# A change to a kernel

A Trainium2 kernel in raw Bass. Each change is traced through the code before it is run; then its result is given, and at the end why.

## The inputs

From the reference program:

~~~python
kernel_name = 'mk_gnn_preln_d1_gnn_r8_6ca9d3'
_drawn_inputs = setup_inputs
def setup_inputs(seed: int=0):
    np.random.seed(seed)
    _w = jnp.asarray
    def _rec_inputs():
        import jax
        import jax.numpy as jnp
        _gk = jax.random.key(seed)
        x = -0.000202 + 1 * jax.random.normal(jax.random.fold_in(_gk, 1), (12500, 64), jnp.float32)
        src = jax.random.randint(jax.random.fold_in(_gk, 2), (200000,), 0, 12500, jnp.int32)
        dst = jnp.minimum((12500 * jax.random.uniform(jax.random.fold_in(_gk, 3), (200000,)) ** 2.0).astype(jnp.int32), 99999)
        _o = jnp.argsort(dst, stable=True)
        src = src[_o]
        dst = dst[_o]
        edge_attr_32 = 0.000196303 + 1.00016 * jax.random.normal(jax.random.fold_in(_gk, 11), (200000, 32), jnp.float32)
        return (x, src, dst, edge_attr_32)
    x, src, dst, edge_attr_32 = _rec_inputs()
    def _L0_gnn_setup():
        import jax, jax.numpy as jnp
        import numpy as np
        N, D, E, ED, L = (12500, 64, 100000, 32, 5)
        LN_EPS = 1e-05
        def _leaky(x):
            return jax.nn.leaky_relu(x, negative_slope=0.1)
        key = jax.random.key(seed)
        ks = jax.random.split(key, 16)
        s = 0.05
        return {'x': jax.random.normal(ks[0], (N, D), dtype=jnp.float32), 'edge_index': jax.random.randint(ks[1], (2, E), 0, N, dtype=jnp.int64), 'edge_attr': jax.random.normal(ks[2], (E, ED), dtype=jnp.float32), 'W1': jax.random.normal(ks[3], (L, D, 2 * D), dtype=jnp.float32) * s, 'b1': jnp.zeros((L, 2 * D), dtype=jnp.float32), 'W2': jax.random.normal(ks[4], (L, 2 * D, D), dtype=jnp.float32) * s, 'b2': jnp.zeros((L, D), dtype=jnp.float32), 'We1': jax.random.normal(ks[5], (L, ED, D), dtype=jnp.float32) * s, 'be1': jnp.zeros((L, D), dtype=jnp.float32), 'We2': jax.random.normal(ks[6], (L, D, D), dtype=jnp.float32) * s, 'be2': jnp.zeros((L, D), dtype=jnp.float32), 'res_w': jnp.ones((L,), dtype=jnp.float32), 'dot_scale': jnp.ones((L,), dtype=jnp.float32), 'ln_g': jnp.ones((L, D), dtype=jnp.float32), 'ln_b': jnp.zeros((L, D), dtype=jnp.float32)}
    _L0_gnn_all = _L0_gnn_setup()
    _L0_gnn_in = {k: v for k, v in _L0_gnn_all.items() if k in ('W1', 'b1', 'W2', 'b2', 'We1', 'be1', 'We2', 'be2', 'res_w', 'dot_scale', 'ln_g', 'ln_b')}
    del _L0_gnn_all
    return {'x': x, 'src': src, 'dst': dst, 'edge_attr_32': edge_attr_32, 'L0_gnn_W1': _L0_gnn_in['W1'], 'L0_gnn_b1': _L0_gnn_in['b1'], 'L0_gnn_W2': _L0_gnn_in['W2'], 'L0_gnn_b2': _L0_gnn_in['b2'], 'L0_gnn_We1': _L0_gnn_in['We1'], 'L0_gnn_be1': _L0_gnn_in['be1'], 'L0_gnn_We2': _L0_gnn_in['We2'], 'L0_gnn_be2': _L0_gnn_in['be2'], 'L0_gnn_res_w': _L0_gnn_in['res_w'], 'L0_gnn_dot_scale': _L0_gnn_in['dot_scale'], 'L0_gnn_ln_g': _L0_gnn_in['ln_g'], 'L0_gnn_ln_b': _L0_gnn_in['ln_b']}
def setup_inputs(seed=0):
    import zlib
    import numpy as np
    out = dict(_drawn_inputs(seed))
    spreads = {'L0_gnn_b1': (0.0, 0.1),
     'L0_gnn_b2': (0.0, 0.1),
     'L0_gnn_be1': (0.0, 0.1),
     'L0_gnn_be2': (0.0, 0.1),
     'L0_gnn_res_w': (1.0, 0.2),
     'L0_gnn_dot_scale': (1.0, 0.2),
     'L0_gnn_ln_g': (1.0, 0.2),
     'L0_gnn_ln_b': (0.0, 0.1)}
    factors = {}
    for name, (base, spread) in spreads.items():
        noise = np.random.default_rng([zlib.crc32(name.encode()), seed]).standard_normal(out[name].shape)
        drawn = base * np.exp(spread * noise) if base else spread * noise
        out[name] = jnp.asarray(drawn.astype(out[name].dtype))
    for name, factor in factors.items():
        out[name] = (out[name] * factor).astype(out[name].dtype)
    return out
~~~

## The kernel

This version passes the check below. Parts that the changes do not touch are left out, as marked.

~~~python
from contextlib import ExitStack
import concourse.bass as bass
from concourse import mybir
F32 = mybir.dt.float32
I32 = mybir.dt.int32
ALU = mybir.AluOpType
ACT = mybir.ActivationFunctionType
X = mybir.AxisListType.X
P = 128
TILE = 128
HALF = 512
GROUP = 1024
TPG = GROUP // TILE
TPH = HALF // TILE
# ... lines 15 to 17 left out
WIN = 80
SUB = 4
TN = 448
ROWS = TN // SUB
PIECE = TN // 2
PSUB = 2
# ... lines 24 to 32 left out
SPILL_AT = 6
WMAX = 360
REC = 34
# ... lines 36 to 54 left out
def build(nc, a, N, D, E, ED, L):
    NT, NPAD, NG = sizes(N, E)
    NHALF = NPAD // 2
    NPAIR = NT // 2
    H = 2 * D
    FW = NPAD // TN
    NC = NG * TPG
    EPT = SUBS * SUB_TILES
    GB0 = EPT * TILE // GROUP
    GR = NG - GB0
    GA = GR + 1
    BUCKETS = FW * SUB
    BG = BUCKETS // TPG
    NB = CHUNKS * BG
    SLOT_ROWS = BUCKETS * 2 * CAP
    SPILL = CHUNKS * SLOT_ROWS
# ... lines 71 to 79 left out
    def a_at(s):
        return a_before(s) if 0 <= s < STEPS and a_before(s + 1) > a_before(s) else None
    def b_at(s):
        return s if 0 <= s < NB else None
    def real(k):
        return k - (k > SPILL_AT)
# ... lines 86 to 109 left out
    h_rows = [nc.dram_tensor(f"h_rows{p}", (NPAD, D), F32, kind="Internal").ap() for p in range(2)]
    slots = nc.dram_tensor("slots", (DUMP + EPT * TILE, REC), F32, kind="Internal").ap()
    slot_attr = nc.dram_tensor("slot_attr", (NB, 2 * ED, HALF), F32, kind="Internal").ap()
    slot_pick = nc.dram_tensor("slot_pick", (NB, ROWS, GROUP), F32, kind="Internal").ap()
    with ExitStack() as ctx:
# ... lines 115 to 118 left out
        def sem(name):
            return ctx.enter_context(nc.semaphore(name))
# ... lines 121 to 146 left out
        ones = sb("ones", [P, P])
        before = sb("before", [P, P])
        ident = sb("ident", [P, P])
        source_row = sb("source_row", [P, ROWS])
# ... lines 151 to 169 left out
        w2s = sb("w2s", [P, P])
        b2s = sb("b2s", [P, D])
        tenth = sb("tenth", [P, 1])
        src = sb("src", [P, RING_SLOTS, TPG], I32)
        far_src = sb("far_src", [P, TPG], I32)
        far_rows = sb("far_rows", [P, TPG * D])
        far_rel = sb("far_rel", [P, TPG])
# ... lines 177 to 182 left out
        h_out = sb("h_out", [ROWS, 2 * SUB * D])
# ... lines 184 to 188 left out
        sizes_of = dict(rows=RING_SLOTS * TPG * D, pick=2 * TPG * WIN, slot_pick=TPG * WMAX, source_pick=2 * GROUP,
                        source_rows=2 * HALF, hidden=4 * HALF, hid_tenth=HALF, slot_e=HALF, msg=2 * HALF)
# ... lines 191 to 195 left out
        def area(name, n=None, skip=0):
            first = first_of[name] + skip
            return arena[:, first:first + (sizes_of[name] - skip if n is None else n)]
# ... lines 199 to 201 left out
        far_pick = area("rows", TPG * TN).rearrange("p (t w) -> p t w", w=TN)
        source_pick = area("source_pick").rearrange("p (v c) -> p v c", v=2)
        source_rows = area("source_rows").rearrange("p (v c) -> p v c", v=2)
        hidden = area("hidden").rearrange("p (k v c) -> p k v c", k=2, v=2)
        hid_tenth = [area("hid_tenth"), late["tenth"]]
        slot_e = area("slot_e")
# ... lines 208 to 211 left out
        edge_dst = area("source_rows", EPT)
# ... lines 213 to 217 left out
        records = area("hidden", 2 * REC_TILES * REC).rearrange("p (u t r) -> p u t r", u=2, r=REC)
        column = area("hid_tenth")
        column_i = area("slot_e").bitcast(I32)
# ... lines 221 to 224 left out
        PAIR = D + REC
        assert RECORD_BUFS * HALF <= TPG * WMAX + HALF
        slot_records = x_packed[:, 0:RECORD_BUFS * HALF].rearrange("p (v t r) -> p v t r", v=RECORD_BUFS, r=D)
        paired = slot_records.rearrange("p v (j side) r -> p v j (side r)", side=2)
        spill_records = spill_msg[:, 0:TPG * REC].rearrange("p (t r) -> p t r", r=REC)
        turned = source_rows
# ... lines 231 to 233 left out
        e_ps, slot_ps, hid_ps, column_ps, tile_ps = banks[0], banks[1], banks[2:4], banks[4], banks[5]
# ... lines 235 to 240 left out
        x_head_landed, start_landed, dst_landed = sem("x_head_landed"), sem("start_landed"), sem("dst_landed")
        edges_landed, chunk_start_landed = sem("edges_landed"), sem("chunk_start_landed")
        planned, plan_product, plan_ready = sem("planned"), sem("plan_product"), sem("plan_ready")
        filled, consts_ready, column_ready, eps_ready, table_ready = (
            sem("filled"), sem("consts_ready"), sem("column_ready"), sem("eps_ready"), sem("table_ready"))
        prep, counted, totalled = sem("prep"), sem("counted"), sem("totalled")
        node_w_landed, ln_landed, edge_w_landed = sem("node_w_landed"), sem("ln_landed"), sem("edge_w_landed")
        scale_ready, w2s_ready = sem("scale_ready"), sem("w2s_ready")
        empty_ready, emptied = sem("empty_ready"), [sem(f"emptied{h}") for h in range(2)]
        hot_ready, rank_ready, rank_taken, rank_past, ranked = (
            sem("hot_ready"), sem("rank_ready"), sem("rank_taken"), sem("rank_past"), sem("ranked"))
        carried, spill_counted, places_ready, edges_placed = (
            sem("carried"), sem("spill_counted"), sem("places_ready"), sem("edges_placed"))
        record_landed = [sem(f"record_landed{v}") for v in range(2)]
        record_filled = sem("record_filled")
        record_sent = [sem(f"record_sent{v}") for v in range(2)]
        slots_landed = [sem(f"slots_landed{v}") for v in range(RECORD_BUFS)]
        rel_taken, turn_ready, turned_out, row_ready, hot_made = (
            sem("rel_taken"), sem("turn_ready"), sem("turned_out"), sem("row_ready"), sem("hot_made"))
        turned_stored = [sem(f"turned_stored{v}") for v in range(2)]
        hot_stored = [sem(f"hot_stored{v}") for v in range(2)]
        src_landed = [sem(f"src_landed{u}") for u in range(RING_SLOTS)]
        rows_landed = [sem(f"rows_landed{u}") for u in range(RING_SLOTS)]
        attr_landed = [sem(f"attr_landed{v}") for v in range(2)]
        slot_attr_landed = [sem(f"slot_attr_landed{v}") for v in range(2)]
        source_pick_landed = [sem(f"source_pick_landed{v}") for v in range(2)]
        source_rows_landed = [sem(f"source_rows_landed{v}") for v in range(2)]
# ... lines 268 to 274 stand in the diff
        spill_landed, spill_turned, spill_attr_ready, spill_ready = (
            sem("spill_landed"), sem("spill_turned"), sem("spill_attr_ready"), sem("spill_ready"))
        spill_picked, spill_msg_ready = sem("spill_picked"), sem("spill_msg_ready")
        far_rows_landed = [sem(f"far_rows_landed{u}") for u in range(4)]
        far_hid_ready, far_hid_biased, far_hid_acted, far_e_ready, far_e_biased = (
            sem("far_hid_ready"), sem("far_hid_biased"), sem("far_hid_acted"), sem("far_e_ready"), sem("far_e_biased"))
        far_rel_ready, far_picked, far_win_ready, far_added = (
            sem("far_rel_ready"), sem("far_picked"), sem("far_win_ready"), sem("far_added"))
        cent_ready, square_ready, var_ready, std_ready, rstd_ready, norm_ready, low_ready, high_ready = (
            sem("cent_ready"), sem("square_ready"), sem("var_ready"), sem("std_ready"),
            sem("rstd_ready"), sem("norm_ready"), sem("low_ready"), sem("high_ready"))
        y_biased, y_ready, y_acted, h_ready, h_biased = (
            sem("y_biased"), sem("y_ready"), sem("y_acted"), sem("h_ready"), sem("h_biased"))
        h_stored, affine_ready, final_ready, packed_moved, x_landed = (
            sem("h_stored"), sem("affine_ready"), sem("final_ready"), sem("packed_moved"), sem("x_landed"))
        passed = {e: sem(f"passed_{e}") for e in ("sp", "pool", "pe", "dve", "act")}
        block = ctx.enter_context(nc.Block())
        ds = bass.ds
        def own_wait(eng, name):
            eng.sem_inc(passed[name], 1)
        def columns(c):
            return slice(0, TN) if c is None else slice(c * PIECE, (c + 1) * PIECE)
        def upto(q, c=None):
            return 2 * (q + 1) if c is None else 2 * q + c + 1
        def upto_side(q, side, c=None):
            return 4 * q + 2 * (side + 1) if c is None else 4 * q + 2 * c + side + 1
        def counts(c):
            return 2 if c is None else 1
# ... lines 303 to 341 left out
        def edge_steps(eng, step, tile_parts):
            def slot(s):
                go = eng.value_load(tile_go[0:1, s:s + 1], min_val=0, max_val=1)
                t = eng.value_load(tile_at[0:1, s:s + 1], min_val=0, max_val=NT - 1)
                place = eng.value_load(place_at[0:1, s:s + 1], min_val=0, max_val=NT - 1)
                return go, t, place
            now = [None]
            for i in range(-2, STEPS):
                s, kind, sub = slot_at(i)
                def part(at):
                    if s is None or not tile_parts:
                        return
                    if sub == 0 and at == "middle":
                        now[0] = slot(s)
                    body = tile_parts.get((kind, sub, at))
                    if body:
                        go, t, place = now[0]
# ... lines 359 to 362 left out
        def loads(eng):
            return (eng.value_load(far_count[0:1, 0:1], min_val=0, max_val=NG * GROUP),
                    eng.value_load(tiles_in_loop[0:1, 0:1], min_val=0, max_val=NT - 1))
        def other_tiles(eng, begin, body, pieces):
            with eng.If(begin < NT - 1):
                with eng.Fori(begin, NT - 1) as place:
                    t = eng.value_load(tile_of[0:1, ds(place, 1)], min_val=0, max_val=NT - 1)
# ... lines 370 to 386 left out
        def sub_values(values, ph):
            first, end = PHASES[ph]
            return values[:, first:end].unsqueeze(1).to_broadcast((P, SUB_TILES, end - first))
        @block.sync
        def _(sp):
            x_tiles = a["x_t"].rearrange("d (t s c) -> s d t c", s=2, c=TN)
            def load_x(begin, end, landed):
                for side in range(2):
                    to = x_packed[side * D:(side + 1) * D, begin * TN:end * TN]
                    sp.dma_start(to.rearrange("d (t c) -> d t c", c=TN),
# ... lines 397 to 399 left out
            sp.dma_start(chunk_start[:, :], a["chunk_starts"].to_broadcast((P, SUBS))).then_inc(chunk_start_landed, 16)
            sp.wait_ge(empty_ready, 2)
            def clear(c):
                to = slots[c * SLOT_ROWS:(c + 1) * SLOT_ROWS, :].rearrange("(p s) r -> p (s r)", p=P)
                sp.dma_start(to, empty).then_inc(emptied[min(c // 2, 1)], 16)
            for c in range(2):
                clear(c)
            to = slots[SPILL:SPILL + GROUP, :].rearrange("(p s) r -> p (s r)", p=P)
            sp.dma_start(to, empty[:, 0:TPG * REC]).then_inc(emptied[0], 16)
# ... lines 409 to 412 left out
            sp.dma_start(start_i[:, :], a["starts"].to_broadcast((P, 2 * NG))).then_inc(start_landed, 16)
            sp.wait_ge(emptied[0], 16 * 3)
            sp.wait_ge(emptied[1], 16 * (CHUNKS - 2))
            own_wait(sp, "sp")
            sp.dma_start(dst_i, a["dst_tiles"]).then_inc(dst_landed, 16)
            sp.wait_ge(edges_placed, 2)
            own_wait(sp, "sp")
# ... lines 420 to 425 left out
            def load_attr(i):
                sp.dma_start(attr[:, i % 2, :], one(a["attr_t"], GB0 + i)).then_inc(attr_landed[i % 2], 16)
            def load_slot_attr(i):
                sp.dma_start(slot_attr_in[:, i % 2, :], one(slot_attr, i)).then_inc(slot_attr_landed[i % 2], 16)
            def load_source_pick(i):
                sp.dma_start(source_pick[0:ROWS, i % 2, :], one(slot_pick, i)).then_inc(source_pick_landed[i % 2], 16)
# ... lines 432 to 439 left out
            def store_h(k, t, place, parity):
                sp.wait_ge(h_biased, upto(k * NT + place))
                for side in range(2):
                    to = h_rows[parity][ds(t * 2 * TN + side * TN, TN), :]
                    sp.dma_start(to.rearrange("(p s) f -> p (s f)", s=SUB),
                                 h_out[:, side * SUB * D:(side + 1) * SUB * D]).then_inc(h_stored, 16)
            def store_h_piece(k, c, parity):
                sp.wait_ge(h_biased, upto(k * NT + NT - 1, c))
                at = (NT - 1) * 2 * TN
                to = h_rows[parity][at:at + 2 * TN, :].rearrange("(side p s) f -> p side (s f)", side=2, s=PSUB)
# ... lines 450 to 461 left out
            def first():
# ... lines 463 to 467 left out
                own_wait(sp, "sp")
# ... lines 469 to 476 left out
                def keep_hot(p):
                    sp.wait_ge(hot_made, 2 * (p + 1))
                    sp.dma_start(slot_pick[p, :, :], source_hot[0:ROWS, p % 2, :]).then_inc(hot_stored[p % 2], 16)
# ... lines 480 to 498 left out
                own_wait(sp, "sp")
# ... lines 500 to 503 left out
            def far_pass(l):
# ... lines 505 to 509 left out
                own_wait(sp, "sp")
            def edges(l, last, parity):
# ... lines 512 to 515 left out
                own_wait(sp, "sp")
# ... lines 517 to 523 left out
                def step(s, part):
                    k, m = a_at(s), b_at(s + 1)
                    if k is not None and (k + RING_SLOTS < GA or not (last or k % RING_SLOTS == SPILL_AT)):
                        if k == SPILL_AT:
                            sp.wait_ge(spill_msg_ready, l + 1)
                        else:
                            sp.wait_ge(msg_ready, l * GR + real(k) + 1)
# ... lines 531 to 533 left out
                    if k is not None and k != SPILL_AT:
                        if real(k) + 2 < GR or not last:
                            sp.wait_ge(hid_ready[0], l * GA + k + 1)
# ... lines 537 to 553 left out
                if not last:
                    sp.wait_ge(added, ADDS * (l + 1) + 1)
                    own_wait(sp, "sp")
# ... lines 557 to 575 left out
        def _(pool):
# ... lines 577 to 602 left out
            def send_records():
                fetch_record(0)
                pool.wait_ge(emptied[0], 16 * 3)
                own_wait(pool, "pool")
                for b in range(RECORDS):
# ... lines 608 to 616 left out
                    own_wait(pool, "pool")
                    for j in range(REC_TILES):
                        if j == REC_TILES // 2 and b + 1 < RECORDS:
                            if b > 0:
                                pool.wait_ge(record_sent[1 - v], 16 * REC_TILES * ((b + 1) // 2))
                                own_wait(pool, "pool")
# ... lines 623 to 628 left out
                own_wait(pool, "pool")
# ... lines 630 to 639 left out
            def far_pass(l, table):
                with pool.Fori(0, NG) as g:
                    pool.wait_ge(far_src_landed, 16 * (l * NG + g + 1))
                    own_wait(pool, "pool")
                    gathers(table, far_src, far_rows, lambda t: far_rows_landed[t % 4])
            def edges(l, last, parity):
                table = h_rows[parity]
                pool.wait_ge(h_stored, 32 * NT * (l + 1))
                own_wait(pool, "pool")
                for i in range(GA):
                    u = i % RING_SLOTS
                    if i == SPILL_AT:
                        pool.wait_ge(spill_ready, 2)
                        if i >= RING_SLOTS:
                            pool.wait_ge(msg_ready, l * GR + real(i - RING_SLOTS) + 1)
# ... lines 655 to 658 left out
                    own_wait(pool, "pool")
                    gathers(table, index, rows[:, u, :], lambda t: rows_landed[u], real_tiles[i])
                pool.wait_ge(plan_ready, 2)
                own_wait(pool, "pool")
# ... lines 663 to 666 left out
        def _(pe):
            def centered(t, to, c=None):
                to = to[:, columns(c)]
# ... lines 670 to 672 left out
            def variance(q, j, to, c=None):
                pe.wait_ge(square_ready, upto(q, c))
                pe.matmul(to[:, columns(c)], spread[:, :], square[:, j, columns(c)], start=True, stop=True
                          ).then_inc(var_ready, counts(c))
            def y_side(q, t, to, side, c=None):
                nodes, ready = ((low, low_ready), (high, high_ready))[side]
                pe.wait_ge(ready, upto(q, c))
                own_wait(pe, "pe")
                pe.matmul(to[:, columns(c)], node_w[0:D, 0:H], nodes(t, c), start=True, stop=True
                          ).then_inc(y_ready, counts(c))
            def y(q, t, to, c=None):
                for side in range(2):
                    y_side(q, t, to[side], side, c)
            def h(q, to, c=None):
                begin, end = columns(c).start, columns(c).stop
                sub = SUB if c is None else PSUB
                n = (end - begin) // sub
                for side in range(2):
                    pe.wait_ge(y_acted, upto_side(q, side, c))
                    for s in range(sub):
                        at = (side * sub + s) * D
                        mm = pe.matmul(to[0:n, at:at + D], y_act[:, side, begin + s * n:begin + (s + 1) * n],
                                       node_w[:, H:H + D], start=True, stop=True)
                mm.then_inc(h_ready, counts(c))
            def rank_edges():
                pe.wait_ge(consts_ready, 5)
                own_wait(pe, "pe")
                so_far, batches = 0, 0
                for ph, (first, end) in enumerate(PHASES):
                    n, wide = end - first, (end - first) * BUCKETS
                    for i in range(SUB_TILES):
                        to = rank_ps[i % 2][:, 0:wide]
# ... lines 705 to 707 left out
                        own_wait(pe, "pe")
                        mm = pe.matmul(to, before[:, :], rank_hot[:, i % 2, 0:wide], start=True, stop=(i == 0))
                        if i > 0:
                            pe.wait_ge(rank_past, so_far + i)
                            mm = pe.matmul(to, ones[:, :], rank_sum[:, 0:wide], start=False, stop=True)
                        mm.then_inc(rank_ready, 1)
                        if i + 1 in RANK_CUTS[ph]:
# ... lines 715 to 717 left out
                            own_wait(pe, "pe")
                            pe.matmul(spill_ps[:, 0:size], before[:, :], over[:, 0:size], start=True, stop=False)
                            pe.matmul(spill_ps[:, 0:size], ones[:, :], carry[:, 0:size], start=False, stop=True
                                      ).then_inc(spill_counted, 1)
                    so_far += SUB_TILES
            def turn_slots():
                pe.wait_ge(column_ready, 5 + 2 * len(PHASES))
                own_wait(pe, "pe")
                def turn(p):
# ... lines 727 to 730 left out
                    for j in range(TPH):
                        mm = pe.transpose(turn_ps[p % 2][0:PAIR, j * TILE:(j + 1) * TILE],
                                          paired[:, v, j, 0:PAIR], ident[:, :])
                    mm.then_inc(turn_ready, 1)
                def turn_spill():
# ... lines 736 to 738 left out
                    own_wait(pe, "pe")
                    for j in range(TPH):
                        for side in range(2):
                            mm = pe.matmul(turn_ps[0][side * D:side * D + REC, j * TILE:(j + 1) * TILE],
                                           spill_records[:, side * TPH + j, :], ident[:, :], start=True, stop=True)
                    mm.then_inc(spill_turned, 1)
                def source_of(p):
                    pe.wait_ge(turned_out, p + 1)
                    for side in range(2):
# ... lines 748 to 750 left out
                        pe.matmul(source_row_ps[side][0:ROWS, :], source_row[at, :], turned[at, p % 2, :],
# ... lines 752 to 758 left out
            def first():
# ... lines 760 to 763 left out
                def step(t, j, head, norm, mlp, rows):
# ... lines 765 to 773 left out
                    if head:
                        if begun:
                            pe.wait_ge(norm_ready, upto(t))
                            own_wait(pe, "pe")
# ... lines 778 to 785 left out
                pe.matmul(plan_ps[0][0:NT, 0:1], ones[:, 0:NT], far_sum[:, :], start=True, stop=True
                          ).then_inc(totalled, 1)
                pe.wait_ge(planned, 1)
                pe.matmul(plan_ps[1][0:NT, 0:NT], ones[0:NT, 0:NT], plan[:, 2, 0:NT], start=True, stop=True
                          ).then_inc(plan_product, 1)
                pe.wait_ge(planned, 2)
                for c in range(2):
                    pe.matmul(plan_ps[2 + c][0:1, 0:NS], due[:, 6 + c:7 + c], plan[:, 0, 0:NS], start=True, stop=True
                              ).then_inc(plan_product, 1)
                pe.wait_ge(plan_ready, 2)
                turn_slots()
# ... lines 797 to 806 stand in the diff
                    n = l * NG + g
# ... lines 808 to 814 stand in the diff
                            at = (2 * (t % TPH) + t // TPH) * D
                            mm = pe.matmul(far_ps[0:D, 0:TN], msg[:, 0, at:at + D], far_pick[:, t, :],
                                           start=(t == 0), stop=(t == TPG - 1))
                        mm.then_inc(far_win_ready, 1)
                pe.wait_ge(far_added, (l + 1) * NG * FW + 1)
                own_wait(pe, "pe")
            def edges(l, last):
# ... lines 822 to 828 stand in the diff
                    edge_hidden(k, attributes).then_inc(hid_ready[k], 1)
                def window_sums(k):
                    for j in range(TPH):
                        for side in range(2):
                            at = (2 * j + side) * D
                            mm = pe.matmul(win_ps[side * D:(side + 1) * D, 0:WIN], msg[:, 0, at:at + D],
                                           pick[:, k % 2, side * TPH + j, :], start=(j == 0), stop=(j == TPH - 1))
                            if j == TPH - 1:
                                mm.then_inc(win_ready, 1)
                def chunk_sums(i):
                    c = i // BG
                    w = widths[c]
                    for j in range(TPH):
                        for side in range(2):
                            at, k = (2 * j + side) * D, 2 * j + side
                            for half in range(2):
                                slots_of = slice(half * D, (half + 1) * D)
                                mm = pe.matmul(sum_ps[half][side * D:(side + 1) * D, 0:w], msg[slots_of, 1, at:at + D],
                                               slot_places[i % 2][slots_of, k * w:(k + 1) * w],
                                               start=(i % BG == 0 and j == 0),
                                               stop=(ends_chunk(i) and j == TPH - 1 and side == 1))
                                if j == TPH - 1:
                                    mm.then_inc(sum_ready, 1)
                    if ends_chunk(i):
                        pe.wait_ge(spill_picked, l * CHUNKS + c + 1)
                        pe.wait_ge(spill_msg_ready, l + 1)
                        own_wait(pe, "pe")
                        for half in range(2):
                            q = 2 * c + half
                            k, first_row = q * SPILL_CAP // TILE, q * SPILL_CAP % TILE
                            at, rows_of = (2 * (k % TPH) + k // TPH) * D, slice(first_row, first_row + SPILL_CAP)
                            pe.matmul(sum_ps[half][0:D, 0:w], spill_msg[rows_of, at:at + D], spill_pick[rows_of, 0:w],
                                      start=False, stop=True).then_inc(sum_ready, 2)
                def gathered(i):
                    pe.wait_ge(source_pick_landed[i % 2], 16 * (l * (NB // 2) + i // 2 + 1))
                    pe.wait_ge(source_rows_landed[i % 2], 16 * (l * (NB // 2) + i // 2 + 1))
                    for k in range(TPG):
                        side, j = k % 2, k // 2
                        for half in range(2):
# ... lines 868 to 874 stand in the diff
                    k = a_at(s + 2)
                    if k is not None:
                        pe.wait_ge(added, l * ADDS + adds_before(s) + 1)
                        if k == SPILL_AT:
                            pe.wait_ge(spill_attr_ready, 2)
                            hidden_of(0, k, GA, spill_attr)
                        else:
                            v = real(k) % 2
                            pe.wait_ge(attr_landed[v], 16 * (l * attr_loads[v] + real(k) // 2 + 1))
                            hidden_of(0, k, GA, attr[:, v, :])
                    k = b_at(s + 2)
                    if k is not None:
# ... lines 887 to 916 stand in the diff
                    pe.wait_ge(added, l * ADDS + sums_before + 1)
                    if last:
                        pe.wait_ge(norm_ready, upto(k * NT + place - 1))
                    else:
                        pe.wait_ge(h_biased, upto(k * NT + place - 1))
                    own_wait(pe, "pe")
                    centered(t, tile_ps)
                def tile_variance(t, place, sums_before, acted):
                    pe.wait_ge(added, l * ADDS + sums_before + 1)
                    pe.wait_ge(hid_acted[0], l * GA + acted)
                    variance(k * NT + place, 0, win_ps)
                    pe.wait_ge(std_ready, upto(k * NT + place))
                    own_wait(pe, "pe")
# ... lines 930 to 938 left out
                def tile(t, place):
                    tile_centered(t, place, ADDS)
                    tile_variance(t, place, ADDS, GA)
# ... lines 942 to 960 left out
                own_wait(pe, "pe")
# ... lines 962 to 977 left out
        def _(act):
# ... lines 979 to 984 left out
            def root(q, of, c=None):
                act.wait_ge(var_ready, upto(q, c))
                act.activation(std[:, columns(c)], of[:, columns(c)], ACT.Sqrt, bias=eps[:, :]
                               ).then_inc(std_ready, counts(c))
            def biased_side(q, of, side, c=None):
                act.wait_ge(y_ready, upto_side(q, side, c))
                sub = SUB if c is None else PSUB
                act.activation(y_sum[:, side, columns(c)].rearrange("p (s r) -> p r s", s=sub),
                               of[:, columns(c)].rearrange("p (r s) -> p r s", s=sub), ACT.Identity,
                               bias=node_w[:, H + 2 * D:H + 2 * D + 1]).then_inc(y_biased, counts(c))
# ... lines 995 to 997 left out
            def turn_slots():
                for p in range(NB):
# ... lines 1000 to 1003 left out
                    act.activation(turned[0:PAIR, p % 2, :], turn_ps[p % 2][0:PAIR, :], ACT.Identity
# ... lines 1005 to 1010 left out
                for side in range(2):
                    act.activation(spill_attr[side * ED:(side + 1) * ED, :], turn_ps[0][side * D:side * D + ED, :],
                                   ACT.Identity).then_inc(spill_attr_ready, 1)
# ... lines 1014 to 1026 left out
                node_tiles(act, step)
                act.wait_ge(plan_ready, 2)
                turn_slots()
            def hidden_tenth(k):
                return act.activation(hid_tenth[k], hid_ps[k][:, :], ACT.Identity, scale=SLOPE, bias=tenth[:, :])
            def far_pass(l):
                with act.Fori(0, NG) as g:
                    act.wait_ge(far_hid_ready, l * NG + g + 1)
                    hidden_tenth(0).then_inc(far_hid_biased, 1)
# ... lines 1036 to 1047 stand in the diff
                def tile_root(t, place):
                    root(k * NT + place, win_ps)
                def tile_affine(t, place, c=None):
                    act.wait_ge(ln_landed, 16 * k)
                    if last:
                        act.wait_ge(packed_moved, 32 + 16 * place)
                    act.wait_ge(norm_ready, upto(k * NT + place, c))
                    if last:
                        act.activation(final[:, columns(c)], normed[:, columns(c)], ACT.Identity,
                                       scale=ln_w[:, 0:1], bias=ln_w[:, 1:2]).then_inc(affine_ready, counts(c))
                    else:
                        act.activation(low(t, c), normed[0:D, columns(c)], ACT.Identity, scale=ln_w[0:D, 0:1],
                                       bias=ln_w[0:D, 1:2]).then_inc(low_ready, counts(c))
                        act.activation(high(t, c), normed[D:P, columns(c)], ACT.Identity, scale=ln_w[D:P, 0:1],
                                       bias=ln_w[D:P, 1:2]).then_inc(high_ready, counts(c))
# ... lines 1063 to 1097 left out
        def _(dve):
# ... lines 1099 to 1108 left out
            dve.memset(ones[:, :], 1.0).then_inc(filled, 1)
            dve.memset(ident[:, :], 0.0).then_inc(filled, 1)
            dve.memset(state[:, NPAD:NPAD + WMAX], 0.0).then_inc(added, 1)
# ... lines 1112 to 1129 left out
            def split_edges():
# ... lines 1131 to 1142 left out
                prepared(dve.tensor_scalar(blocks, fours, 1.0 / ROWS, -0.5 + 0.5 / ROWS, ALU.mult, ALU.add))
                prepared(dve.tensor_scalar_add(blocks, blocks, NEAREST))
                prepared(dve.tensor_scalar_add(blocks, blocks, -NEAREST))
                prepared(dve.scalar_tensor_tensor(low_part[:, :], blocks, -float(ROWS), fours, ALU.mult, ALU.add))
# ... lines 1147 to 1161 left out
            def rank_edges():
                gap, dump, spill_gap, source, inside, bucket, rank = split_edges()
                def hot(i, ph, so_far, n):
                    if so_far + i > 1:
                        dve.wait_ge(rank_past, so_far + i - 1)
                    of = in_phase(bucket, ph)[:, i, :].unsqueeze(2).to_broadcast((P, n, BUCKETS))
                    dve.tensor_tensor(rank_hot[:, i % 2, 0:n * BUCKETS].rearrange("p (c b) -> p c b", b=BUCKETS),
                                      bucket_ps[:, 0:BUCKETS].unsqueeze(1).to_broadcast((P, n, BUCKETS)),
# ... lines 1170 to 1326 left out
            def turn_slots():
                for p in range(NB):
# ... lines 1329 to 1334 left out
                    for side in range(2):
                        dve.wait_ge(row_ready, 2 * p + side + 1)
                        dve.tensor_scalar(source_hot[0:ROWS, p % 2, side * HALF:(side + 1) * HALF],
                                          source_row_ps[side][0:ROWS, :], part[0:ROWS, :], None, ALU.is_equal
# ... lines 1339 to 1360 left out
            def h_sum_piece(q, of, c):
                dve.wait_ge(h_ready, upto(q, c))
                dve.tensor_tensor(piece_rows[:, c, :].rearrange("p (s f) -> p s f", f=D),
                                  of[0:PROWS, 0:2 * PSUB * D].rearrange("p (s f) -> p s f", f=D),
                                  node_w[0:PROWS, H + D:H + 2 * D].unsqueeze(1).to_broadcast((PROWS, 2 * PSUB, D)),
                                  ALU.add).then_inc(h_biased, 1)
            def h_sum(q, of, stored):
                dve.wait_ge(h_ready, upto(q))
                if stored is not None:
                    dve.wait_ge(h_stored, stored)
                dve.tensor_tensor(h_out[:, :].rearrange("p (s f) -> p s f", f=D),
                                  of[0:ROWS, :].rearrange("p (s f) -> p s f", f=D),
                                  node_w[0:ROWS, H + D:H + 2 * D].unsqueeze(1).to_broadcast((ROWS, 2 * SUB, D)),
# ... lines 1374 to 1397 left out
            def edge_biased(out, of):
                return dve.tensor_tensor(out.rearrange("p (t f) -> p t f", f=D), of.rearrange("p (t f) -> p t f", f=D),
                                         b2s[:, :].unsqueeze(1).to_broadcast((P, TPG, D)), ALU.add)
            def one_hot(out, tiles, n, where):
                return dve.tensor_tensor(out, column_ps[:, 0:n].unsqueeze(1).to_broadcast((P, tiles, n)),
                                         where.unsqueeze(2).to_broadcast((P, tiles, n)), ALU.is_equal)
            def far_pass(l):
                with dve.Fori(0, NG) as g:
                    n = l * NG + g
                    dve.tensor_copy(far_rel[:, :], far[:, ds(g * TPG, TPG)]).then_inc(far_rel_ready, 1)
                    dve.wait_ge(far_hid_biased, n + 1)
                    edge_leaky(0, hidden[:, 0, 0, :]).then_inc(far_hid_acted, 1)
                    dve.wait_ge(far_e_ready, n + 1)
                    edge_biased(e_ps[:, :], e_ps[:, :]).then_inc(far_e_biased, 1)
# ... lines 1412 to 1414 left out
                    dve.tensor_tensor(msg[:, 0, :], far_rows[:, :], e_ps[:, :], ALU.mult)
                    with dve.Fori(0, FW) as w:
                        m = n * FW + w
                        dve.wait_ge(far_rel_ready, n * (FW + 1) + w + 1)
                        one_hot(far_pick, TPG, TN, far_rel[:, :]).then_inc(far_picked, 1)
# ... lines 1420 to 1426 left out
                    own_wait(dve, "dve")
            def edges(l, last):
# ... lines 1429 to 1432 left out
                dve.tensor_scalar_mul(w2s[:, :], edge_w[:, P:2 * P], scale[:, :]).then_inc(w2s_ready, 1)
                dve.tensor_scalar_mul(b2s[:, :], edge_w[:, 2 * P:2 * P + D], scale[:, :]).then_inc(w2s_ready, 1)
                dve.tensor_scalar_mul(tenth[:, :], edge_w[:, 2 * P + D:2 * P + D + 1], SLOPE).then_inc(w2s_ready, 1)
                dve.wait_ge(w2s_ready, 3 * (l + 1))
                own_wait(dve, "dve")
                def acted(k, i, n):
                    dve.wait_ge(tenth_ready[k], l * n + i + 1)
                    edge_leaky(k, hidden[:, k, i % 2, :]).then_inc(hid_acted[k], 1)
                def window_added(s, k):
                    dve.wait_ge(win_ready, 2 * (l * GR + real(k) + 1))
                    for side in range(2):
                        dve.wait_ge(added, l * ADDS + adds_before(s) + side + 1)
                        window = state[:, ds(window_start[side], WIN)]
                        dve.tensor_tensor(window, window, win_ps[side * D:(side + 1) * D, 0:WIN],
                                          ALU.add).then_inc(added, 1)
                def chunk_added(s):
                    c = s // BG
                    w = widths[c]
                    starts = [dve.value_load(chunk_start[0:1, 2 * c + half:2 * c + half + 1], min_val=0, max_val=NPAD)
                              for half in range(2)]
                    dve.wait_ge(sum_ready, 4 * (l * (NB + CHUNKS) + s + 1 + c + 1))
                    for n in range(4):
                        half, side = n // 2, n % 2
                        dve.wait_ge(added, l * ADDS + adds_before(s + 1) - 4 + n + 1)
                        window = state[:, ds(starts[half], w)]
                        dve.tensor_tensor(window, window, sum_ps[half][side * D:(side + 1) * D, 0:w],
                                          ALU.add).then_inc(added, 1)
                window_start = [None, None]
                def step(s, part):
# ... lines 1462 to 1468 stand in the diff
                            for t in range(SPILL_TILES):
                                at = (2 * (t % TPH) + t // TPH) * D
                                ins = dve.tensor_tensor(spill_msg[:, at:at + D], rows[:, u, at:at + D], e_ps[:, at:at + D],
                                                        ALU.mult)
                            ins.then_inc(spill_msg_ready, 1)
                        else:
# ... lines 1475 to 1481 stand in the diff
                        dve.tensor_tensor(msg[:, 1, :], slot_e, slot_ps[:, :], ALU.mult).then_inc(slot_msg_ready, 1)
                    m, i = a_at(s + 1), b_at(s + 1)
                    if m is not None and m != SPILL_AT:
                        at = real(m) * TPG
                        one_hot(pick[:, m % 2, :, :], TPG, WIN, rel[:, at:at + TPG])
# ... lines 1487 to 1498 stand in the diff
                        one_hot(slot_places[i % 2][:, 0:TPG * w].rearrange("p (t w) -> p t w", w=w), TPG, w,
                                slot_rel[:, i * TPG:(i + 1) * TPG])
                        if ends_chunk(i):
# ... lines 1502 to 1512 stand in the diff
                def tile_norm(t, place, c=None, of=tile_ps):
                    normalize(k * NT + place, of, c)
                def tile_rstd(t, place):
                    inverted(k * NT + place)
                def tile_normed(t, place):
                    scaled(k * NT + place, tile_ps)
                def tile_final(t, place, c=None):
                    dve.wait_ge(affine_ready, upto(place, c))
                    dve.wait_ge(x_landed, 32 * (place + 1))
# ... lines 1522 to 1561 left out
def kernel(x, src, dst, edge_attr_32, L0_gnn_W1, L0_gnn_b1, L0_gnn_W2, L0_gnn_b2, L0_gnn_We1, L0_gnn_be1,
# ... lines 1563 to 1570 left out
    (N, D), (E, ED), L = x.shape, attr.shape, W1.shape[0]
    NT, NPAD, NG = sizes(N, E)
    pad = NG * GROUP - E
    x_t = np.ascontiguousarray(np.pad(x, ((0, NPAD - N), (0, 0))).T)
    src_tiles = np.ascontiguousarray(np.pad(src, (0, pad)).reshape(NG, TPG, TILE).transpose(0, 2, 1))
    dst_all = np.pad(dst, (0, pad), constant_values=NPAD)
    chunked = SUBS * SUB_TILES
    dst_tiles = np.ascontiguousarray(dst_all.reshape(NG * TPG, TILE)[chunked:].T)
# ... lines 1579 to 1612 left out
    aps["y"] = nc.dram_tensor("y", (P, NPAD // 2), F32, kind="ExternalOutput").ap()
    build(nc, aps, N, D, E, ED, L)
    y = run_bass_kernel_spmd(nc, [arrays], core_ids=[0]).results[0]["y"]
    return np.ascontiguousarray(y.reshape(2, D, NT, TN).transpose(2, 0, 3, 1).reshape(NPAD, D)[0:N])
~~~

## The check

Each version is built for the chip and then run in the instruction-level simulator with its race detector on. The run must end, and the outputs must be finite and agree with the reference within bounds. A version can fail by a data race, a semaphore race, a deadlock, NaN or inf, wrong values, a read of memory that it has not written, or a refusal by the build. The simulator fills memory that was never written with NaN and refuses most reads of bytes that still belong to an earlier tile.

## Change 1, to the kernel above

~~~diff
--- before.py
+++ after.py
@@ -268,7 +268,7 @@
         hid_ready, tenth_ready, hid_acted = ([sem(f"{n}{k}") for k in range(2)]
                                              for n in ("hid_ready", "tenth_ready", "hid_acted"))
         e_ready, slot_e_ready, source_ready = sem("e_ready"), sem("slot_e_ready"), sem("source_ready")
-        e_biased, slot_e_biased = sem("e_biased"), sem("slot_e_biased")
+        e_begun, slot_e_begun, slot_e_kept, banks_written = sem("e_begun"), sem("slot_e_begun"), sem("slot_e_kept"), sem("banks_written")
         msg_ready, slot_msg_ready = sem("msg_ready"), sem("slot_msg_ready")
         win_ready, sum_ready, added = sem("win_ready"), sem("sum_ready"), sem("added")
         far_src_landed, far_attr_landed = sem("far_src_landed"), sem("far_attr_landed")
@@ -797,10 +797,10 @@
             def edge_hidden(k, attributes):
                 rows_of = slice(D, P) if k == 0 else slice(0, D)
                 return pe.matmul(hid_ps[k][:, :], edge_w[rows_of, 0:P], attributes, start=True, stop=True)
-            def edge_out(acts, to):
+            def edge_out(acts, to, onto_bias):
                 for j in range(TPH):
                     mm = pe.matmul(to[:, j * P:(j + 1) * P], acts[:, j * TILE:(j + 1) * TILE],
-                                   w2s[:, :], start=True, stop=True)
+                                   w2s[:, :], start=not onto_bias, stop=True, skip_group_check=onto_bias)
                 return mm
             def far_pass(l):
                 with pe.Fori(0, NG) as g:
@@ -808,7 +808,7 @@
                     pe.wait_ge(far_attr_landed, 16 * (n + 1))
                     edge_hidden(0, far_attr).then_inc(far_hid_ready, 1)
                     pe.wait_ge(far_hid_acted, n + 1)
-                    edge_out(hidden[:, 0, 0, :], e_ps).then_inc(far_e_ready, 1)
+                    edge_out(hidden[:, 0, 0, :], e_ps, False).then_inc(far_e_ready, 1)
                     with pe.Fori(0, FW) as w:
                         pe.wait_ge(far_picked, n * FW + w + 1)
                         for t in range(TPG):
@@ -822,7 +822,13 @@
                 pe.wait_ge(edge_w_landed, 16 * (l + 1))
                 pe.wait_ge(w2s_ready, 3 * (l + 1))
                 pe.wait_ge(h_biased, 2 * (l + 1) * NT)
+                pe.wait_ge(spill_attr_ready, 2)
                 own_wait(pe, "pe")
+                for to in (e_ps, slot_ps):
+                    for j in range(TPH):
+                        mm = pe.matmul(to[:, j * P:(j + 1) * P], ident[:, :], ones[:, :], start=(j == 0), stop=True,
+                                       skip_group_check=True)
+                mm.then_inc(banks_written, 1)
                 def hidden_of(k, i, n, attributes):
                     if i > 0:
                         pe.wait_ge(hid_acted[k], l * n + i)
@@ -868,7 +874,8 @@
                             slot = (side * TPH + j) * TILE + half * D
                             mm = pe.matmul(slot_ps[half * D:(half + 1) * D, k * D:(k + 1) * D],
                                            source_pick[0:ROWS, i % 2, slot:slot + D],
-                                           source_rows[0:ROWS, i % 2, k * D:(k + 1) * D], start=True, stop=True)
+                                           source_rows[0:ROWS, i % 2, k * D:(k + 1) * D], start=(k == 0), stop=True,
+                                           skip_group_check=True)
                             if k == TPG - 1:
                                 mm.then_inc(source_ready, 1)
                 def step(s, part):
@@ -887,30 +894,26 @@
                         pe.wait_ge(slot_attr_landed[k % 2], 16 * (l * (NB // 2) + k // 2 + 1))
                         hidden_of(1, k, NB, slot_attr_in[:, k % 2, :])
                     now, m = a_at(s), a_at(s + 1)
-                    if now == SPILL_AT:
-                        pe.wait_ge(spill_msg_ready, l + 1)
-                    elif now is not None:
-                        pe.wait_ge(msg_ready, l * GR + real(now) + 1)
                     if m is not None:
                         pe.wait_ge(hid_acted[0], l * GA + m + 1)
-                        edge_out(hidden[:, 0, m % 2, :], e_ps).then_inc(e_ready, 1)
-                    k = b_at(s)
-                    if k is not None:
-                        pe.wait_ge(slot_msg_ready, l * NB + k + 1)
+                        pe.wait_ge(e_begun, l * GA + m + 1)
+                        edge_out(hidden[:, 0, m % 2, :], e_ps, True).then_inc(e_ready, 1)
                     k = b_at(s + 1)
                     if k is not None:
                         pe.wait_ge(hid_acted[1], l * NB + k + 1)
-                        edge_out(hidden[:, 1, k % 2, :], slot_ps).then_inc(slot_e_ready, 1)
+                        pe.wait_ge(slot_e_begun, l * NB + k + 1)
+                        edge_out(hidden[:, 1, k % 2, :], slot_ps, True).then_inc(slot_e_ready, 1)
                     if now is not None and now != SPILL_AT:
+                        pe.wait_ge(msg_ready, l * GR + real(now) + 1)
                         pe.wait_ge(hid_acted[0], l * GA + a_before(s + 3))
                         window_sums(now)
                     if b_at(s) is not None:
-                        if k is None:
-                            own_wait(pe, "pe")
+                        pe.wait_ge(slot_msg_ready, l * NB + s + 1)
+                        own_wait(pe, "pe")
                         chunk_sums(s)
                     part("middle")
                     if k is not None:
-                        pe.wait_ge(slot_e_biased, l * NB + k + 1)
+                        pe.wait_ge(slot_e_kept, l * NB + k + 1)
                         gathered(k)
                 k = l + 1
                 def tile_centered(t, place, sums_before):
@@ -1036,12 +1039,32 @@
             def edges(l, last):
                 k = l + 1
                 act.wait_ge(w2s_ready, 3 * (l + 1))
+                act.wait_ge(banks_written, l + 1)
                 own_wait(act, "act")
+                def bias(to):
+                    return act.activation(to[:, :].rearrange("p (t f) -> p t f", f=D),
+                                          b2s[:, :].unsqueeze(1).to_broadcast((P, TPG, D)), ACT.Identity)
                 def step(s, part):
+                    now, m = a_at(s), a_at(s + 1)
+                    if now == SPILL_AT:
+                        act.wait_ge(spill_msg_ready, l + 1)
+                    elif now is not None:
+                        act.wait_ge(msg_ready, l * GR + real(now) + 1)
+                    if m is not None:
+                        bias(e_ps).then_inc(e_begun, 1)
+                    i = b_at(s)
+                    if i is not None:
+                        act.wait_ge(slot_msg_ready, l * NB + i + 1)
+                    i = b_at(s + 1)
+                    if i is not None:
+                        bias(slot_ps).then_inc(slot_e_begun, 1)
                     for side, n, k in ((0, GA, a_at(s + 2)), (1, NB, b_at(s + 2))):
                         if k is not None:
                             act.wait_ge(hid_ready[side], l * n + k + 1)
                             hidden_tenth(side).then_inc(tenth_ready[side], 1)
+                    if i is not None:
+                        act.wait_ge(slot_e_ready, l * NB + i + 1)
+                        act.activation(slot_e, slot_ps[:, :], ACT.Identity).then_inc(slot_e_kept, 1)
                     part("middle")
                 def tile_squared(t, place):
                     squared(k * NT + place, 0, tile_ps)
@@ -1462,7 +1485,7 @@
                     k = a_at(s)
                     if k is not None:
                         u = k % RING_SLOTS
-                        dve.wait_ge(e_biased, l * GA + k + 1)
+                        dve.wait_ge(e_ready, l * GA + k + 1)
                         so_far = sum(real_tiles[j] for j in range(k + 1) if j % RING_SLOTS == u)
                         dve.wait_ge(rows_landed[u], 16 * (slot_tiles[u] * l + so_far))
                         if k == SPILL_AT:
@@ -1475,7 +1498,7 @@
                             dve.tensor_tensor(msg[:, 0, :], rows[:, u, :], e_ps[:, :], ALU.mult).then_inc(msg_ready, 1)
                     i = b_at(s)
                     if i is not None:
-                        dve.wait_ge(slot_e_biased, l * NB + i + 1)
+                        dve.wait_ge(slot_e_kept, l * NB + i + 1)
                         dve.wait_ge(source_ready, 2 * (l * NB + i + 1))
                         if i > 0:
                             dve.wait_ge(sum_ready, 4 * (l * (NB + CHUNKS) + i + i // BG))
@@ -1487,12 +1510,11 @@
                     for side, n, j in ((0, GA, a_at(s + 2)), (1, NB, b_at(s + 2))):
                         if j is not None:
                             acted(side, j, n)
-                    if i is not None:
-                        dve.wait_ge(slot_e_ready, l * NB + i + 1)
-                        edge_biased(slot_e, slot_ps[:, :]).then_inc(slot_e_biased, 1)
-                    if m is not None:
-                        dve.wait_ge(e_ready, l * GA + m + 1)
-                        edge_biased(e_ps[:, :], e_ps[:, :]).then_inc(e_biased, 1)
+                    if k is not None and k != SPILL_AT:
+                        group = GB0 + real(k)
+                        window_start[:] = [dve.value_load(start_i[0:1, 2 * group + side:2 * group + side + 1],
+                                                          min_val=0, max_val=NPAD) for side in range(2)]
+                        window_added(s, k)
                     part("middle")
                     if i is not None:
                         w = widths[i // BG]
@@ -1502,11 +1524,6 @@
                             c = i // BG
                             t = 2 * c * SPILL_CAP // TILE
                             one_hot(spill_pick[:, 0:w].unsqueeze(1), 1, w, spill_rel[:, t:t + 1]).then_inc(spill_picked, 1)
-                    if k is not None and k != SPILL_AT:
-                        group = GB0 + real(k)
-                        window_start[:] = [dve.value_load(start_i[0:1, 2 * group + side:2 * group + side + 1],
-                                                          min_val=0, max_val=NPAD) for side in range(2)]
-                        window_added(s, k)
                     if ends_chunk(s):
                         chunk_added(s)
                 k = l + 1
~~~

### Trace

1. The diff, hunk by hunk.
- Semaphores: `e_biased`, `slot_e_biased` go; `e_begun`, `slot_e_begun`, `slot_e_kept`, `banks_written` come.
- `edge_out` gains `onto_bias`: `start=not onto_bias`, onto `e_ps` (banks[0]) or `slot_ps` (banks[1]).
- PE `far_pass` passes `False`.
- PE `edges` head: waits `spill_attr_ready`, runs 2 × 4 matmuls `ident`·`ones` into both banks, increments `banks_written`.
- `gathered`: `start=(k == 0)`.
- PE `step`: waits on `e_begun`, `slot_e_begun`, `slot_e_kept`; the `msg_ready` and `slot_msg_ready` waits move down; the `spill_msg_ready` wait goes.
- ACT `edges`: waits `banks_written`; writes `b2s` into both banks; copies `slot_ps` to `slot_e`.
- DVE `step`: waits `e_ready` and `slot_e_kept`; both `edge_biased` calls go; `window_added` moves before `part("middle")`.

2. Do the accumulating matmuls find their bits set? The Trainium skill, page "PSUM — Partial Sum Buffer", states that a first matmul clears the bits of the whole bank on the quadrants it writes, that ScalarE writes leave bits alone, and that a matmul without the flag adds only where the bit is set. It warns that a seed is overwritten where the bit is clear.
- Priming: j = 0 clears the bank on 128 partitions and sets columns 0..127; j = 1..3 set 128..511. Both banks end fully set.
- `e_ps`: `edge_out(..., True)` never clears, so trips m = 0..GA−1 add onto the bias.
- `slot_ps` after `gathered`: k = 0, half 0 clears quadrants 0–1; k = 0, half 1 clears quadrants 2–3. For k = 1..7 the columns k·64 are clear, so they overwrite and set. All 512 columns are set again.
- `far_pass` clears `e_ps` with four `start=True` matmuls, but each `edges` call primes again.
The values come out as bias plus product, equal to the old `edge_biased`.

3. Are the operands legal? ACT writes fp32 into PSUM from a broadcast SBUF `b2s`, shape (128, 8, 64) = 512 columns. `ident` and `ones` are [128, 128] SBUF. `b2s` is written by DVE and covered by `act.wait_ge(w2s_ready, 3 * (l + 1))`. The semaphore count grows by 2.

4. Priming writes against earlier users. `pe.wait_ge(spill_attr_ready, 2)` covers ACT's reads of `turn_ps[0]`. The bank mapping of `turn_ps` is in lines left out. ACT's first bias follows `act.wait_ge(banks_written, l + 1)`, whose increment sits on the last matmul; matmuls complete in program order, so all eight are done.

5. The chain on `e_ps`, layer 0. Step −1 (m = 0): ACT bias, `e_begun` = 1; PE waits 1, adds, `e_ready` = 1. Step 0: DVE waits `e_ready` ≥ 1, multiplies, `msg_ready` = 1; ACT waits `msg_ready` ≥ 1 before the next bias. At now = 6 ACT waits `spill_msg_ready` ≥ 1. In a step with now = None, the previous wait stands earlier in ACT's stream. Each write of the bank follows its reader.

6. The chain on `slot_ps`. Step −1 (i = 0): bias, `slot_e_begun` = 1; PE `edge_out`, `slot_e_ready` = 1; ACT copy, `slot_e_kept` = 1; PE `gathered(0)`, `source_ready` = 2. Step 0: DVE waits both, `slot_msg_ready` = 1; ACT waits 1 before bias and, later, the overwrite of `slot_e`. Last trip s = NB−1: i is None, no bias and no copy. ACT's bias and copy on one bank are separated through PE's semaphores.

7. Is there a cycle in step s? ACT: `msg_ready(now)`, bias, `slot_msg_ready(s)`, bias, `hid_ready(s+2)`, tenth, `slot_e_ready(s+1)`. PE issues `hidden_of` first, needing `added` from step s−1 and `hid_acted` of the previous trip. Then `edge_out` twice, needing ACT's two biases, which need only the head of DVE's step s. `window_sums(now)` waits `hid_acted[0] ≥ a_before(s + 3)`, which DVE's `acted` gives after ACT's tenth. DVE's `window_added` comes after `acted` and waits `win_ready`. No instruction waits on a later one.

8. What did the removed DVE block carry? It held `dve.wait_ge(slot_e_ready, l * NB + i + 1)` and `dve.wait_ge(e_ready, l * GA + m + 1)` in the middle of step s, with i, m taken at s+1. PE issues those `edge_out` calls after its whole step s−1, so these waits told DVE that `window_sums`, `chunk_sums(s−1)` and its spill matmuls were complete. DVE's writes into `pick`, `msg`, `slot_places`, `spill_pick` and `hidden`, which PE reads, are now retested.

9. `pick[:, m % 2]`, written in step s for m = a_at(s+1), last read by `window_sums(m − 2)`. DVE's `window_added` for that trip waited `win_ready` in an earlier step. For m = 8 the reader would be trip 6, which has no window sums; trip 4 is older. `msg[:, 0]` is likewise behind `win_ready` of the previous trip. Ordered.

10. `slot_places[i % 2]`, written after `part("middle")` in step s with i = s+1. Its last reader is `chunk_sums(s − 1)`, since (s−1) % 2 = (s+1) % 2. The head of step s has `dve.wait_ge(sum_ready, 4 * (l * (NB + CHUNKS) + i + i // BG))` with i = s. For s = 1 that is 4, the four increments of `chunk_sums(0)` at j = 3. For s = BG it is 4·(BG+1), including the spill pair. That line closes it, and covers `msg[:, 1]` too.

11. `spill_pick`, written when `ends_chunk(i)`, read by the spill matmuls at the end of the previous chunk. FW = NPAD/448 = 28, BUCKETS = 112, BG = 14. The write for chunk 1 is at step 26; the wait of step 14 already covered the reads of step 13.

12. Does PE write a buffer too early now? `chunk_sums(s)` at a chunk start (s = 14) overwrites `sum_ps`, read by `chunk_added(13)` at the end of DVE step 13. PE waits `slot_msg_ready ≥ l * NB + 15`, issued by DVE after those adds; `chunk_added` chains on `added`, and PE's head wait `added ≥ l * ADDS + adds_before(s) + 1` covers them when a_at(s+2) exists. `window_sums` overwrites `win_ps` behind the same `added` wait and `msg_ready`.

13. `win_ps` is shared with `tile_variance`, which waits `added ≥ l * ADDS + sums_before + 1`; ACT's `tile_root` reads it and PE waits `std_ready`. `window_added` now comes earlier on DVE, so that wait is met sooner, and the order of `added` increments (window pair, then chunk four) matches `adds_before(s) + side + 1` still. The values of `sums_before` and the mapping of `win_ps` are in lines left out.

14. `hidden[:, k, i % 2]`, written by `acted` for j at s+2, last read by `edge_out` for j−2. DVE waited `e_ready ≥ l * GA + k + 1` for trip j−2 by its own step head; on side 1, `slot_e_kept` for i = s implies `slot_e_ready` through ACT. `hid_tenth` is overwritten behind `hid_ready`, which PE raises after `hid_acted` of the previous trip.

15. Across layers: the priming write follows `h_biased ≥ 2 * (l + 1) * NT` and `w2s_ready`, both raised by DVE after the previous layer's reads of the banks. The far pass's reads of `e_ps` end behind `pe.wait_ge(far_added, ...)`.

16. Weighing. No fault is certain from the printed lines. The riskiest new access is ACT's bias write into `slot_ps` and `e_ps` followed by accumulation; `act.wait_ge(slot_msg_ready, l * NB + i + 1)`, `act.wait_ge(msg_ready, ...)` and the priming matmuls with `start=(k == 0)` in `gathered` close it. The remaining risks are a race through a wait lost with the DVE block, then cleared bits from an aliased bank. The forecast is a pass.

Verdict before the run: it passes the check (chance of passing: 62 in 100).

### Result

The version passed the check.

## Why change 1 passed

A near version failed with a data race:

~~~text
RaceCondition: Single-core race (core 0)
WRITE(bank0) without proper synchronization with prior op READ(bank0) which is Activation instruction #450, but this WRITE is only synchronized with Activation instructions through #447.
Prior Instruction I-43711 : ACT Activation wait:S[spill_turned]>=1 out=[dt.float32@nodes_state_set+826880:[[12904, 32], [1, 512]]] in=[dt.float32@bank0_set:[[512, 32], [1, 512]], 0, 1, 0] func=ActivationFunctionType.Identity  update:S[spill_attr_ready]++1
Current Instruction I-43754 : ACT Activation out=[dt.float32@bank0_set:[[512, 128], [1, 512]]] in=[dt.float32@b2s_set:[[64, 128], [0, 8], [1, 64]], 0, 1, 0] func=ActivationFunctionType.Identity  update:S[e_begun]++1
~~~

From that version to this one (the hunks that bear on the fault; one other is left out):

~~~diff
--- before.py
+++ after.py
@@ -269,5 +269,5 @@
                                              for n in ("hid_ready", "tenth_ready", "hid_acted"))
         e_ready, slot_e_ready, source_ready = sem("e_ready"), sem("slot_e_ready"), sem("source_ready")
-        e_begun, slot_e_begun, slot_e_kept = sem("e_begun"), sem("slot_e_begun"), sem("slot_e_kept")
+        e_begun, slot_e_begun, slot_e_kept, banks_written = sem("e_begun"), sem("slot_e_begun"), sem("slot_e_kept"), sem("banks_written")
         msg_ready, slot_msg_ready = sem("msg_ready"), sem("slot_msg_ready")
         win_ready, sum_ready, added = sem("win_ready"), sem("sum_ready"), sem("added")
@@ -824,5 +823,11 @@
                 pe.wait_ge(w2s_ready, 3 * (l + 1))
                 pe.wait_ge(h_biased, 2 * (l + 1) * NT)
+                pe.wait_ge(spill_attr_ready, 2)
                 own_wait(pe, "pe")
+                for to in (e_ps, slot_ps):
+                    for j in range(TPH):
+                        mm = pe.matmul(to[:, j * P:(j + 1) * P], ident[:, :], ones[:, :], start=(j == 0), stop=True,
+                                       skip_group_check=True)
+                mm.then_inc(banks_written, 1)
                 def hidden_of(k, i, n, attributes):
                     if i > 0:
@@ -870,5 +875,6 @@
                             mm = pe.matmul(slot_ps[half * D:(half + 1) * D, k * D:(k + 1) * D],
                                            source_pick[0:ROWS, i % 2, slot:slot + D],
-                                           source_rows[0:ROWS, i % 2, k * D:(k + 1) * D], start=True, stop=True)
+                                           source_rows[0:ROWS, i % 2, k * D:(k + 1) * D], start=(k == 0), stop=True,
+                                           skip_group_check=True)
                             if k == TPG - 1:
                                 mm.then_inc(source_ready, 1)
@@ -1034,4 +1040,5 @@
                 k = l + 1
                 act.wait_ge(w2s_ready, 3 * (l + 1))
+                act.wait_ge(banks_written, l + 1)
                 own_wait(act, "act")
                 def bias(to):
~~~

The most fragile place is ACT's first `bias(e_ps)` of layer 0. It writes bank0, which ACT's spill copy in `turn_slots` had just read. In the near version, I-43754 is that write (`b2s` in, `bank0` out, `e_begun`). I-43711 is `act.activation(spill_attr[...], turn_ps[0][...])`: it reads 32 partitions of 512 columns from `bank0` and raises `spill_attr_ready`. The deciding rule comes from the message: a write must be synchronized with an earlier read, even when both are on the Activation engine.

This version closes it through PE. `pe.wait_ge(spill_attr_ready, 2)` covers both spill copies. The 2 × 4 priming matmuls follow, the last raises `banks_written`, and `act.wait_ge(banks_written, l + 1)` precedes the first bias. Before change 1, no printed ACT line wrote `e_ps`.

The second risk is values. The Trainium skill, page "PSUM — Partial Sum Buffer", states that ScalarE writes leave the written-bits alone and that a seed is overwritten where the bit is clear. The priming `start=(j == 0)` and `start=(k == 0)` in `gathered` leave all 512 columns set. With `start=True` on every k, only columns 448..511 would stay set; that failure is not run. The simulator pass settles nothing about the chip.

The trace in hindsight. Steps 2 and 4 decided it. Step 2 traced the written-bits through priming and `gathered`. Step 4 named both waits that close the near version's race, but applied them separately; it did not chain them to order ACT's bias after ACT's own read of `turn_ps[0]`.



Step 4 rested on the left-out bank mapping of `turn_ps`; the message shows that `turn_ps[0]` is bank0. Step 11 took FW = 28 without the printed `sizes`, step 12 left open the trips without `a_at(s + 2)`, and steps 13 and 15 rested on left-out lines. For the simulator, the pass settles both closing doubts: a wait lost with the DVE block, and bits cleared through an aliased bank.

To carry over. When a bias moves from an add after the matmul to a ScalarE seed in PSUM that matmuls accumulate onto, check that every column's written-bit is set at each accumulation. Check also that the first seed write is ordered by semaphore after the bank's last reader on another engine, and by a wait or an explicit drain after a reader of the same bytes on the same engine, also under an aliased name.
